# A change to a kernel

A Trainium2 kernel in raw Bass. Each change is traced through the code before it is run; then its result is given, and at the end why.

## The inputs

From the reference program:

~~~python
kernel_name = 'mk_dlrm_tower_d1_rec_r8_7e53a9'
~~~

The reference program's inputs, by name, type and shape:

~~~text
dense_ctx: float32 [1024, 16]
ids: int32 [1024, 32]
tbl_0: float32 [1250, 16]
tbl_1: float32 [1000, 16]
tbl_2: float32 [1000, 16]
tbl_3: float32 [12500, 16]
tbl_4: float32 [12500, 16]
tbl_5: float32 [1250, 16]
tbl_6: float32 [1000, 16]
tbl_7: float32 [12500, 16]
tbl_8: float32 [12500, 16]
tbl_9: float32 [1250, 16]
tbl_10: float32 [125000, 16]
tbl_11: float32 [1000, 16]
tbl_12: float32 [1250, 16]
tbl_13: float32 [125000, 16]
tbl_14: float32 [1250, 16]
tbl_15: float32 [125000, 16]
tbl_16: float32 [1250, 16]
tbl_17: float32 [125000, 16]
tbl_18: float32 [125000, 16]
tbl_19: float32 [125000, 16]
tbl_20: float32 [1000, 16]
tbl_21: float32 [1000, 16]
tbl_22: float32 [12500, 16]
tbl_23: float32 [1000, 16]
tbl_24: float32 [1250, 16]
tbl_25: float32 [1250, 16]
tbl_26: float32 [1000, 16]
tbl_27: float32 [12500, 16]
tbl_28: float32 [1000, 16]
tbl_29: float32 [1000, 16]
tbl_30: float32 [125000, 16]
tbl_31: float32 [1250, 16]
W_top1: float32 [208, 512]
b_top1: float32 [512]
W_top2: float32 [512, 256]
b_top2: float32 [256]
W_top3: float32 [256, 1]
L0_rec_W0: float32 [32, 32, 64]
L0_rec_W1: float32 [32, 64, 64]
L0_rec_W2: float32 [32, 64, 64]
~~~

## The kernel

This version passes the check below.

~~~python
from contextlib import ExitStack
import numpy as np
import concourse.bass as bass
from concourse import mybir
F32 = mybir.dt.float32
I32 = mybir.dt.int32
ALU = mybir.AluOpType
ACT = mybir.ActivationFunctionType
BATCH, FIELDS, DIM, HID = 1024, 32, 16, 64
P128 = 128
QUAD = 32
TILES = BATCH // P128
DPP = 4
PPT = DIM // DPP
PAIRS = TILES * PPT
COLS = DPP * P128
CHUNK = COLS // 2
ROT = P128 // FIELDS
L1_FULL = FIELDS // 2 // ROT
L1_TILES = L1_FULL + 1
WHEEL = FIELDS + FIELDS // 2
MT = FIELDS // 4
GROUP = 4
GROUPS = 2 * MT // GROUP
TPC = FIELDS // PPT
TOP1, TOP2 = 512, 256
M1, M2 = TOP1 // P128, TOP2 // P128
HALF = BATCH // 2
def build_program(nc, dense_t, ids, tables, w0_fwd, w0_bwd, w1_cin, w2_cin,
                  w_top1_z, w_top1_dense, b_top1, w_top2, b_top2, w_top3, y_out):
    ctx = ExitStack()
    with ctx:
        def sb(name, shape, dt=F32):
            return ctx.enter_context(nc.sbuf_tensor(name, shape, dt))
        def pb(name, shape):
            return ctx.enter_context(nc.psum_tensor(name, shape, F32))
        def sem(name):
            return ctx.enter_context(nc.semaphore(name))
        ids_sb = sb("ids_sb", [P128, FIELDS], I32)
        rows = sb("rows", [P128, FIELDS, DIM])
        rows4 = sb("rows4", [P128, DIM, 4, FIELDS])
        ident = sb("ident", [P128, P128])
        x4 = sb("x4", [P128, 2, COLS])
        rot = sb("rot", [P128, 2, L1_TILES, COLS])
        z1 = sb("z1", [P128, 2, L1_TILES, COLS])
        xb = sb("xb", [P128, PPT, MT, COLS])
        z = sb("z", [P128, GROUPS, GROUP, COLS])
        r = [sb(f"r{n}", [P128, PPT, CHUNK]) for n in (1, 2, 3)]
        zacc = [sb(f"zacc{n}", [P128, CHUNK]) for n in (1, 2, 3)]
        zsum = [sb(f"zsum{n}", [P128, BATCH]) for n in (1, 2, 3)]
        w0_sb = sb("w0_sb", [P128, L1_TILES, HID])
        w0b_sb = sb("w0b_sb", [P128, L1_FULL, HID])
        w1_sb = sb("w1_sb", [P128, 2 * MT, HID])
        w2_sb = sb("w2_sb", [P128, 2 * MT, HID])
        wt1_sb = sb("wt1_sb", [P128, 3, TOP1])
        wt1d_sb = sb("wt1d_sb", [DIM, TOP1])
        wt2_sb = sb("wt2_sb", [P128, M1, TOP2])
        wt3_sb = sb("wt3_sb", [P128, M2])
        bt1_sb = sb("bt1_sb", [P128, M1])
        bt2_sb = sb("bt2_sb", [P128, M2])
        dense_sb = sb("dense_sb", [DIM, BATCH])
        h1 = xb[:, 0, :, :].rearrange("p (h m) n -> p h m n", h=2)
        h2 = xb[:, 1, 0:2 * M2, :].rearrange("p (h m) n -> p h m n", h=2)
        y_sb = xb[0:1, 2, 0:2, :].rearrange("p h n -> p (h n)")
        wheel = nc.dram_tensor("wheel", (2, WHEEL, COLS), F32, kind="Internal").ap()
        xk = [pb(f"xk{n}", [P128, 2, COLS]) for n in (2, 3)]
        acc = [pb(f"acc{n}", [P128, COLS]) for n in range(2)]
        turned = pb("turned", [P128, COLS])
        tower = pb("tower", [P128, COLS])
        h1_ps = [xk[0][:, 0, :], xk[0][:, 1, :], xk[1][:, 0, :], xk[1][:, 1, :]]
        h2_ps = [acc[0][:, :], acc[1][:, :]]
        y_ps = [turned[0:1, :], tower[0:1, :]]
        ids_loaded = [sem(f"ids_loaded{c}") for c in range(PPT)]
        gathered = [sem(f"gathered{c}") for c in range(PPT)]
        gather_let_go = sem("gather_let_go")
        ident_zero, ident_ready = sem("ident_zero"), sem("ident_ready")
        cin_w_loaded = [sem("w0_loaded"), sem("w1_loaded"), sem("w2_loaded")]
        w0_ready = sem("w0_ready")
        tower_loaded = sem("tower_loaded")
        rows_spread = sem("rows_spread")
        pair_turned = sem("pair_turned")
        x4_ready = sem("x4_ready")
        wheel_stored = [sem(f"wheel_stored{s}") for s in range(2)]
        rot_loaded = [sem(f"rot_loaded{s}") for s in range(2)]
        xb_loaded = [sem(f"xb_loaded{s}") for s in range(PPT)]
        z1_ready = sem("z1_ready")
        l1_done = sem("l1_done")
        z_ready = [sem("z2_ready"), sem("z3_ready")]
        z_used = [sem("z2_used"), sem("z3_used")]
        r_ready = [sem(f"r{n}_ready") for n in (1, 2, 3)]
        xk_ready = [sem("xk2_ready"), sem("xk3_ready")]
        summed = [sem(f"summed{n}") for n in (1, 2, 3)]
        h1_done, h1_ready = sem("h1_done"), sem("h1_ready")
        h2_done, h2_ready = sem("h2_done"), sem("h2_ready")
        y_done, y_ready, y_stored = sem("y_done"), sem("y_ready"), sem("y_stored")
        def wait(eng, s, value):
            if not isinstance(value, int) or value > 0:
                eng.wait_ge(s, value)
        def in_range(t):
            return not isinstance(t, int) or 0 <= t < PAIRS
        def steps(eng, step, last):
            for tile in range(2):
                for j in range(PPT):
                    step(tile, j)
            with eng.Fori(2, last + 1) as tile:
                for j in range(PPT):
                    step(tile, j)
            for tile in range(last + 1, TILES + 2):
                for j in range(PPT):
                    step(tile, j)
        block = ctx.enter_context(nc.Block())
        @block.sync
        def _(sp):
            def load_ids(tile, c):
                sp.dma_start(ids_sb[:, TPC * c:TPC * (c + 1)],
                             ids[bass.ts(tile, P128), TPC * c:TPC * (c + 1)]).then_inc(ids_loaded[c], 16)
            for c in range(PPT):
                load_ids(0, c)
            sp.dma_start(w0_sb[:, 0:L1_FULL, :], w0_fwd[:, 0:L1_FULL, :]).then_inc(cin_w_loaded[0], 16)
            sp.dma_start(w0_sb[0:FIELDS, L1_FULL, :], w0_fwd[0:FIELDS, L1_FULL, :]).then_inc(cin_w_loaded[0], 16)
            sp.dma_start(w0b_sb[:, :, :], w0_bwd).then_inc(cin_w_loaded[0], 16)
            sp.dma_start(w1_sb[:, :, :], w1_cin).then_inc(cin_w_loaded[1], 16)
            sp.dma_start(w2_sb[:, :, :], w2_cin).then_inc(cin_w_loaded[2], 16)
            for dst, src in ((wt1_sb[:, :, :], w_top1_z), (wt1d_sb[:, :], w_top1_dense), (wt2_sb[:, :, :], w_top2),
                             (wt3_sb[:, :], w_top3), (bt1_sb[:, :], b_top1), (bt2_sb[:, :], b_top2),
                             (dense_sb[:, :], dense_t)):
                sp.dma_start(dst, src).then_inc(tower_loaded, 16)
            def step(tile, j):
                t = PPT * tile + j
                if in_range(t):
                    sp.wait_ge(x4_ready, t + 1)
                    wait(sp, z1_ready, 2 * (t - 2) + 2)
                    sp.dma_start(wheel[j % 2], x4[0:WHEEL, j % 2, :]).then_inc(wheel_stored[j % 2], 16)
                u = t - 1
                if in_range(u):
                    s, slot = (j - 1) % PPT, (j - 1) % 2
                    wait(sp, z_ready[1], GROUPS * (u - 4) + GROUPS)
                    for v in range(MT):
                        row = FIELDS * (v % 4) + 4 * v
                        sp.dma_start(xb[:, s, v, :],
                                     x4[row:row + 4, slot, :].unsqueeze(1).broadcast_to([4, QUAD, COLS]))\
                            .then_inc(xb_loaded[s], 16)
                if in_range(t):
                    slot = j % 2
                    sp.wait_ge(wheel_stored[slot], 16 * (2 * tile + j // 2 + 1))
                    for k in range(L1_FULL):
                        src = wheel[slot, ROT * k:, :]
                        src = bass.AP(src.tensor, src.offset, [[COLS, ROT], [COLS, FIELDS], [1, COLS]])
                        sp.dma_start(rot[:, slot, k, :], src).then_inc(rot_loaded[slot], 16)
                    sp.dma_start(rot[0:FIELDS, slot, L1_FULL, :], wheel[slot, ROT * L1_FULL:, :])\
                        .then_inc(rot_loaded[slot], 16)
                c = (j + 2) % PPT
                nxt = tile + (1 if j < 2 else 2)
                if not isinstance(nxt, int) or nxt < TILES:
                    sp.wait_ge(gathered[c], 16 * TPC * nxt)
                    load_ids(nxt, c)
            for c in range(2):
                sp.wait_ge(gathered[c], 16 * TPC)
                load_ids(1, c)
            steps(sp, step, TILES - 3)
            sp.wait_ge(y_ready, 2)
            sp.dma_start(y_out, y_sb).then_inc(y_stored, 16)
            sp.wait_ge(y_stored, 16)
        @block.gpsimd
        def _(pool):
            def gather(tile, c):
                pool.wait_ge(ids_loaded[c], 16 * (tile + 1))
                wait(pool, rows_spread, tile)
                pool.sem_inc(gather_let_go, 1)
                for n in range(TPC * c, TPC * (c + 1)):
                    pool.indirect_dma_start(
                        out=rows[:, n, :], out_offset=None, in_=tables[n],
                        in_offset=bass.IndirectOffsetOnAxis(ap=ids_sb[:, n:n + 1], axis=0),
                    ).then_inc(gathered[c], 16)
            def dim_sum(n, tile, jj):
                if jj == 0:
                    return
                pool.wait_ge(r_ready[n], PPT * tile + jj + 1)
                wait(pool, summed[n], 4 * tile + jj - 1)
                first = r[n][:, 0, :] if jj == 1 else zacc[n][:, :]
                pool.tensor_tensor(zacc[n][:, :], first, r[n][:, jj, :], ALU.add).then_inc(summed[n], 1)
                if jj == PPT - 1:
                    pool.wait_ge(summed[n], 4 * tile + jj)
                    pool.tensor_tensor(zsum[n][:, bass.ts(tile, P128)], zacc[n][:, 0:P128],
                                       zacc[n][:, P128:CHUNK], ALU.add).then_inc(summed[n], 1)
            for c in range(PPT):
                gather(0, c)
            pool.memset(ident[:, :], 0.0).then_inc(ident_zero, 1)
            pool.wait_ge(ident_zero, 1)
            pool.affine_select(out=ident[:, :], in_=ident[:, :], compare_op=ALU.not_equal, fill=1.0, base=0,
                               pattern=[[-1, P128]], channel_multiplier=1).then_inc(ident_ready, 1)
            def step(tile, j):
                t = PPT * tile + j - 1
                if in_range(t):
                    slot = (j - 1) % 2
                    pool.wait_ge(rot_loaded[slot], 16 * L1_TILES * (2 * tile + (j - 1) // 2 + 1))
                    pool.wait_ge(x4_ready, t + 1)
                    wait(pool, l1_done, t - 1)
                    pool.tensor_tensor(z1[:, slot, 0:L1_FULL, :],
                                       x4[:, slot, :].unsqueeze(1).broadcast_to([P128, L1_FULL, COLS]),
                                       rot[:, slot, 0:L1_FULL, :], ALU.mult).then_inc(z1_ready, 1)
                    pool.tensor_tensor(z1[0:FIELDS, slot, L1_FULL, :], x4[0:FIELDS, slot, :],
                                       rot[0:FIELDS, slot, L1_FULL, :], ALU.mult).then_inc(z1_ready, 1)
                if not isinstance(tile, int) or tile + 1 < TILES:
                    gather(tile + 1, j)
                for n in range(3):
                    lag = 4 + n
                    i, jj = tile + (j - lag) // PPT, (j - lag) % PPT
                    if not isinstance(i, int) or 0 <= i < TILES:
                        dim_sum(n, i, jj)
            steps(pool, step, TILES - 2)
        @block.scalar
        def _(act):
            def spread_rows(tile):
                for c in range(PPT):
                    act.wait_ge(gathered[c], 16 * TPC * (tile + 1))
                wait(act, pair_turned, PPT * tile)
                src = rows[:, :, :].rearrange("p m d -> p d m").unsqueeze(2).broadcast_to([P128, DIM, 4, FIELDS])
                nc.scalar.activation(rows4[:, :, :, :], src, ACT.Copy).then_inc(rows_spread, 1)
            def relu(n, t, tile, jj, done, done_at, bank):
                act.wait_ge(done, done_at)
                wait(act, summed[n], 4 * (tile - 1) + max(jj, 1))
                nc.scalar.activation(r[n][:, jj, :], acc[bank][:, 0:CHUNK], ACT.Relu).then_inc(r_ready[n], 1)
            def spread(n, t, jj):
                act.wait_ge(r_ready[n], t + 1)
                wait(act, z_ready[n], GROUPS * t)
                for u in range(2):
                    for c in range(2):
                        cols = slice(CHUNK * c, CHUNK * (c + 1))
                        if u == 0:
                            for q in (0, 2):
                                last = nc.scalar.activation(
                                    xk[n][QUAD * q:QUAD * (q + 2), u, cols], r[n][HID * c:HID * (c + 1), jj, :], ACT.Copy)
                        else:
                            for q in range(4):
                                k0 = HID * c + QUAD * ((q + u) % 2)
                                last = nc.scalar.activation(
                                    xk[n][QUAD * q:QUAD * (q + 1), u, cols], r[n][k0:k0 + QUAD, jj, :], ACT.Copy)
                    last.then_inc(xk_ready[n], 1)
            spread_rows(0)
            def step(tile, j):
                p = PPT * tile + j
                t = p - 2
                if in_range(t):
                    relu(0, t, tile + (j - 2) // PPT, (j - 2) % PPT, l1_done, t + 1, (3 * j) % 2)
                if in_range(p):
                    slot = j % 2
                    act.wait_ge(pair_turned, p + 1)
                    wait(act, z1_ready, 2 * (p - 2) + 2)
                    wait(act, rot_loaded[slot], 16 * L1_TILES * (2 * tile + j // 2))
                    back = (j - 2) % PPT
                    wait(act, xb_loaded[back], 16 * MT * (tile + (1 if j >= 2 else 0)))
                    nc.scalar.activation(x4[:, slot, :], turned[:, :], ACT.Copy).then_inc(x4_ready, 1)
                if in_range(t):
                    spread(0, t, (j - 2) % PPT)
                t = p - 3
                if in_range(t):
                    relu(1, t, tile + (j - 3) // PPT, (j - 3) % PPT, z_used[0], GROUPS * (t + 1), (3 * j + 1) % 2)
                    spread(1, t, (j - 3) % PPT)
                if j == PPT - 1 and (not isinstance(tile, int) or tile + 1 < TILES):
                    spread_rows(tile + 1)
                t = p - 4
                if in_range(t):
                    relu(2, t, tile - 1, j, z_used[1], GROUPS * (t + 1), (3 * j + 2) % 2)
            steps(act, step, TILES - 2)
            act.wait_ge(tower_loaded, 16 * 7)
            for half in range(2):
                for m in range(M1):
                    act.wait_ge(h1_done, M1 * half + m + 1)
                    nc.scalar.activation(h1[:, half, m, :], h1_ps[m], ACT.Relu, bias=bt1_sb[:, m:m + 1])\
                        .then_inc(h1_ready, 1)
            for half in range(2):
                for m in range(M2):
                    act.wait_ge(h2_done, M2 * half + m + 1)
                    nc.scalar.activation(h2[:, half, m, :], h2_ps[m], ACT.Relu, bias=bt2_sb[:, m:m + 1])\
                        .then_inc(h2_ready, 1)
            for half in range(2):
                act.wait_ge(y_done, half + 1)
                nc.scalar.activation(y_sb[:, HALF * half:HALF * (half + 1)], y_ps[half], ACT.Copy).then_inc(y_ready, 1)
        @block.vector
        def _(dve):
            dve.wait_ge(cin_w_loaded[0], 48)
            for lo, hi, a in ((QUAD, 2 * QUAD, 0), (2 * QUAD, P128, 0), (0, P128, 1)):
                b = L1_FULL if a else 1
                nc.vector.tensor_tensor(w0_sb[lo:hi, a:b, :], w0_sb[lo:hi, a:b, :], w0b_sb[lo:hi, a:b, :],
                                        ALU.add).then_inc(w0_ready, 1)
            def products(n, t, s, tile_s):
                dve.wait_ge(xb_loaded[s], 16 * MT * (tile_s + 1))
                for g in range(GROUPS):
                    u, v0 = g // 2, GROUP * (g % 2)
                    if g % 2 == 0:
                        dve.wait_ge(xk_ready[n], 2 * t + u + 1)
                    if n == 0 and isinstance(t, int) and t == 1:
                        dve.wait_ge(z_used[0], g + 1)
                    elif n == 0:
                        wait(dve, z_used[1], GROUPS * (t - 2) + g + 1)
                    elif not (isinstance(t, int) and t == PAIRS - 1):
                        dve.wait_ge(z_used[0], GROUPS * (t + 1) + g + 1)
                    else:
                        dve.wait_ge(z_used[1], GROUPS * (t - 1) + g + 1)
                    nc.vector.tensor_tensor(z[:, g, :, :], xb[:, s, v0:v0 + GROUP, :],
                                            xk[n][:, u, :].unsqueeze(1).broadcast_to([P128, GROUP, COLS]),
                                            ALU.mult).then_inc(z_ready[n], 1)
            def step(tile, j):
                t = PPT * tile + j - 3
                if in_range(t):
                    products(0, t, (j - 3) % PPT, tile + (j - 3) // PPT)
                t = PPT * tile + j - 4
                if in_range(t):
                    products(1, t, j, tile - 1)
            steps(dve, step, TILES - 1)
        @block.tensor
        def _(pe):
            pe.wait_ge(ident_ready, 1)
            def layer1(t, slot, bank):
                pe.wait_ge(z1_ready, 2 * t + 2)
                wait(pe, r_ready[1], t - 1)
                for k in range(L1_TILES):
                    rows_k = P128 if k < L1_FULL else FIELDS
                    for c in range(2):
                        last = nc.tensor.matmul(acc[bank][HID * c:HID * (c + 1), 0:CHUNK], w0_sb[0:rows_k, k, :],
                                                z1[0:rows_k, slot, k, CHUNK * c:CHUNK * (c + 1)],
                                                start=k == 0, stop=k == L1_TILES - 1)
                last.then_inc(l1_done, 1)
            def layer(n, t, w, bank):
                for g in range(GROUPS):
                    pe.wait_ge(z_ready[n], GROUPS * t + g + 1)
                    for v in range(GROUP):
                        k = GROUP * g + v
                        for c in range(2):
                            last = nc.tensor.matmul(acc[bank][HID * c:HID * (c + 1), 0:CHUNK], w[:, k, :],
                                                    z[:, g, v, CHUNK * c:CHUNK * (c + 1)],
                                                    start=k == 0, stop=k == 2 * MT - 1)
                    last.then_inc(z_used[n], 1)
            def step(tile, j):
                p = PPT * tile + j
                t = p - 2
                if in_range(t):
                    if isinstance(t, int) and t == 0:
                        pe.wait_ge(w0_ready, 3)
                    layer1(t, j % 2, (3 * j) % 2)
                if in_range(p):
                    pe.wait_ge(rows_spread, tile + 1)
                    wait(pe, x4_ready, p)
                    for d in range(DPP):
                        last = nc.tensor.transpose(turned[:, P128 * d:P128 * (d + 1)],
                                                   rows4[:, DPP * j + d, :, :].rearrange("p g m -> p (g m)"), ident[:, :])
                    last.then_inc(pair_turned, 1)
                t = p - 3
                if in_range(t):
                    if isinstance(t, int) and t == 0:
                        pe.wait_ge(cin_w_loaded[1], 16)
                        pe.wait_ge(cin_w_loaded[2], 16)
                    wait(pe, r_ready[2], t - 1)
                    layer(0, t, w1_sb, (3 * j + 1) % 2)
                t = p - 4
                if in_range(t):
                    pe.wait_ge(r_ready[0], t + 3 if not isinstance(t, int) else min(t + 3, PAIRS))
                    if isinstance(t, int) and t == PAIRS - 1:
                        pe.wait_ge(r_ready[2], t)
                    layer(1, t, w2_sb, (3 * j + 2) % 2)
            steps(pe, step, TILES - 1)
            pe.wait_ge(tower_loaded, 16 * 7)
            for half in range(2):
                cols = slice(HALF * half, HALF * (half + 1))
                for n in range(3):
                    pe.wait_ge(summed[n], 4 * (TILES // 2) * (half + 1))
                for m in range(M1):
                    if half == 0:
                        pe.wait_ge(z_ready[m // 2], GROUPS * PAIRS)
                    else:
                        pe.wait_ge(h1_ready, m + 1)
                    ms = slice(P128 * m, P128 * (m + 1))
                    nc.tensor.matmul(h1_ps[m], wt1d_sb[:, ms], dense_sb[:, cols], start=True, stop=False)
                    for n in range(3):
                        last = nc.tensor.matmul(h1_ps[m], wt1_sb[:, n, ms], zsum[n][:, cols], start=False, stop=n == 2)
                    last.then_inc(h1_done, 1)
            for half in range(2):
                for m in range(M2):
                    if half == 0:
                        pe.wait_ge(r_ready[2], PAIRS)
                    else:
                        pe.wait_ge(h2_ready, m + 1)
                    for k in range(M1):
                        pe.wait_ge(h1_ready, M1 * half + k + 1)
                        last = nc.tensor.matmul(h2_ps[m], wt2_sb[:, k, P128 * m:P128 * (m + 1)], h1[:, half, k, :],
                                                start=k == 0, stop=k == M1 - 1)
                    last.then_inc(h2_done, 1)
            pe.wait_ge(x4_ready, PAIRS)
            for half in range(2):
                for k in range(M2):
                    pe.wait_ge(h2_ready, M2 * half + k + 1)
                    last = nc.tensor.matmul(y_ps[half], wt3_sb[:, k:k + 1], h2[:, half, k, :], start=k == 0, stop=k == M2 - 1)
                last.then_inc(y_done, 1)
def rotated(w):
    m = np.arange(FIELDS)[None, :, None]
    s = np.arange(ROT)[:, None, None] + ROT * np.arange(L1_TILES)[None, None, :]
    other = (m + s) % FIELDS
    fwd = w[m, other].reshape(P128, L1_TILES, HID)
    bwd = w[other, m].reshape(P128, L1_TILES, HID)[:, :L1_FULL]
    return np.ascontiguousarray(fwd), np.ascontiguousarray(bwd)
def interleaved(w):
    q = np.arange(4)[:, None, None, None]
    hh = np.arange(QUAD)[None, :, None, None]
    u = np.arange(2)[None, None, :, None]
    v = np.arange(MT)[None, None, None, :]
    out = w[4 * v + q, QUAD * ((q + u) % 2) + hh]
    return np.ascontiguousarray(out.reshape(P128, 2 * MT, HID))
def kernel(**inputs):
    import concourse.bacc as bacc
    from concourse.bass_utils import run_bass_kernel_spmd
    a = {k: np.asarray(v) for k, v in inputs.items()}
    w0_fwd, w0_bwd = rotated(a["L0_rec_W0"])
    z_rows = a["W_top1"][0:3 * HID].reshape(3, HID, TOP1).transpose(1, 0, 2)
    arrays = {
        "dense_t": np.ascontiguousarray(a["dense_ctx"].T),
        "ids": a["ids"],
        "w0_fwd": w0_fwd, "w0_bwd": w0_bwd,
        "w1_cin": interleaved(a["L0_rec_W1"]), "w2_cin": interleaved(a["L0_rec_W2"]),
        "w_top1_z": np.ascontiguousarray(np.concatenate([z_rows, z_rows], axis=0)),
        "w_top1_dense": np.ascontiguousarray(a["W_top1"][3 * HID:]),
        "b_top1": np.ascontiguousarray(a["b_top1"].reshape(M1, P128).T),
        "w_top2": np.ascontiguousarray(a["W_top2"].reshape(M1, P128, TOP2).transpose(1, 0, 2)),
        "b_top2": np.ascontiguousarray(a["b_top2"].reshape(M2, P128).T),
        "w_top3": np.ascontiguousarray(a["W_top3"].reshape(M2, P128).T),
    }
    for n in range(FIELDS):
        arrays[f"tbl_{n}"] = a[f"tbl_{n}"]
    nc = bacc.Bacc("TRN2", target_bir_lowering=False, num_devices=1)
    aps = {k: nc.dram_tensor(k, v.shape, mybir.dt.from_np(v.dtype), kind="ExternalInput").ap()
           for k, v in arrays.items()}
    y = nc.dram_tensor("y", (1, BATCH), F32, kind="ExternalOutput").ap()
    build_program(nc, aps["dense_t"], aps["ids"], [aps[f"tbl_{n}"] for n in range(FIELDS)],
                  aps["w0_fwd"], aps["w0_bwd"], aps["w1_cin"], aps["w2_cin"], aps["w_top1_z"],
                  aps["w_top1_dense"], aps["b_top1"], aps["w_top2"], aps["b_top2"], aps["w_top3"], y)
    result = run_bass_kernel_spmd(nc, [arrays], core_ids=[0])
    return result.results[0]["y"].reshape(BATCH, 1)
~~~

## The check

Each version is built for the chip and then run in the instruction-level simulator with its race detector on. The run must end, and the outputs must be finite and agree with the reference within bounds. A version can fail by a data race, a semaphore race, a deadlock, NaN or inf, wrong values, a read of memory that it has not written, or a refusal by the build. The simulator fills memory that was never written with NaN and refuses most reads of bytes that still belong to an earlier tile. The race detector takes semaphore waits and drains, with what follows from them, as order. Queue order serves between TensorE's matmuls and transposes, except in the row-tile case below; on another engine it does not order a compute instruction's write after an earlier compute instruction's read, whatever the distance. It also counts as data races, when nothing orders them, two engines on one PSUM bank and 32-partition quadrant, reads included; two matmuls from different row tiles of one tiling mode into one bank and quadrant; and two Pool instructions in which different Q7 cores both read or both write the same 16 partitions, the cores being counted from each operand's start partition. A wait on an engine's compute instruction covers its earlier compute instructions. Most reads of SBUF or PSUM bytes last written under another tensor's name are refused, padding included.

## Change 1, to the kernel above

~~~diff
--- before.py
+++ after.py
@@ -6,6 +6,7 @@
 I32 = mybir.dt.int32
 ALU = mybir.AluOpType
 ACT = mybir.ActivationFunctionType
+SUMS = 5
 BATCH, FIELDS, DIM, HID = 1024, 32, 16, 64
 P128 = 128
 QUAD = 32
@@ -19,6 +20,7 @@
 L1_FULL = FIELDS // 2 // ROT
 L1_TILES = L1_FULL + 1
 WHEEL = FIELDS + FIELDS // 2
+DVE_PAIRS = PPT
 MT = FIELDS // 4
 GROUP = 4
 GROUPS = 2 * MT // GROUP
@@ -27,7 +29,7 @@
 M1, M2 = TOP1 // P128, TOP2 // P128
 HALF = BATCH // 2
 def build_program(nc, dense_t, ids, tables, w0_fwd, w0_bwd, w1_cin, w2_cin,
-                  w_top1_z, w_top1_dense, b_top1, w_top2, b_top2, w_top3, y_out):
+                  w_top1, b_top1, w_top2, b_top2, w_top3, y_out):
     ctx = ExitStack()
     with ctx:
         def sb(name, shape, dt=F32):
@@ -45,20 +47,20 @@
         z1 = sb("z1", [P128, 2, L1_TILES, COLS])
         xb = sb("xb", [P128, PPT, MT, COLS])
         z = sb("z", [P128, GROUPS, GROUP, COLS])
-        r = [sb(f"r{n}", [P128, PPT, CHUNK]) for n in (1, 2, 3)]
-        zacc = [sb(f"zacc{n}", [P128, CHUNK]) for n in (1, 2, 3)]
-        zsum = [sb(f"zsum{n}", [P128, BATCH]) for n in (1, 2, 3)]
+        r12 = sb("r12", [P128, PPT, COLS])
+        r3 = sb("r3", [HID, PPT, COLS])
+        r = [r12[0:HID, :, :], r12[HID:P128, :, :], r3[:, :, :]]
+        zacc = [sb("zacc12", [P128, COLS]), sb("zacc3", [HID, COLS])]
+        zsum = [sb("zsum12", [P128, BATCH]), sb("zsum3d", [HID + DIM, BATCH])]
         w0_sb = sb("w0_sb", [P128, L1_TILES, HID])
         w0b_sb = sb("w0b_sb", [P128, L1_FULL, HID])
         w1_sb = sb("w1_sb", [P128, 2 * MT, HID])
         w2_sb = sb("w2_sb", [P128, 2 * MT, HID])
-        wt1_sb = sb("wt1_sb", [P128, 3, TOP1])
-        wt1d_sb = sb("wt1d_sb", [DIM, TOP1])
+        wt1_sb = sb("wt1_sb", [P128, 2, TOP1])
         wt2_sb = sb("wt2_sb", [P128, M1, TOP2])
         wt3_sb = sb("wt3_sb", [P128, M2])
         bt1_sb = sb("bt1_sb", [P128, M1])
         bt2_sb = sb("bt2_sb", [P128, M2])
-        dense_sb = sb("dense_sb", [DIM, BATCH])
         h1 = xb[:, 0, :, :].rearrange("p (h m) n -> p h m n", h=2)
         h2 = xb[:, 1, 0:2 * M2, :].rearrange("p (h m) n -> p h m n", h=2)
         y_sb = xb[0:1, 2, 0:2, :].rearrange("p h n -> p (h n)")
@@ -69,7 +71,7 @@
         tower = pb("tower", [P128, COLS])
         h1_ps = [xk[0][:, 0, :], xk[0][:, 1, :], xk[1][:, 0, :], xk[1][:, 1, :]]
         h2_ps = [acc[0][:, :], acc[1][:, :]]
-        y_ps = [turned[0:1, :], tower[0:1, :]]
+        y_ps = [turned[0:1, :], tower[QUAD:QUAD + 1, :]]
         ids_loaded = [sem(f"ids_loaded{c}") for c in range(PPT)]
         gathered = [sem(f"gathered{c}") for c in range(PPT)]
         gather_let_go = sem("gather_let_go")
@@ -89,7 +91,7 @@
         z_used = [sem("z2_used"), sem("z3_used")]
         r_ready = [sem(f"r{n}_ready") for n in (1, 2, 3)]
         xk_ready = [sem("xk2_ready"), sem("xk3_ready")]
-        summed = [sem(f"summed{n}") for n in (1, 2, 3)]
+        summed = [sem("summed12"), sem("summed3")]
         h1_done, h1_ready = sem("h1_done"), sem("h1_ready")
         h2_done, h2_ready = sem("h2_done"), sem("h2_ready")
         y_done, y_ready, y_stored = sem("y_done"), sem("y_ready"), sem("y_stored")
@@ -121,34 +123,36 @@
             sp.dma_start(w0b_sb[:, :, :], w0_bwd).then_inc(cin_w_loaded[0], 16)
             sp.dma_start(w1_sb[:, :, :], w1_cin).then_inc(cin_w_loaded[1], 16)
             sp.dma_start(w2_sb[:, :, :], w2_cin).then_inc(cin_w_loaded[2], 16)
-            for dst, src in ((wt1_sb[:, :, :], w_top1_z), (wt1d_sb[:, :], w_top1_dense), (wt2_sb[:, :, :], w_top2),
-                             (wt3_sb[:, :], w_top3), (bt1_sb[:, :], b_top1), (bt2_sb[:, :], b_top2),
-                             (dense_sb[:, :], dense_t)):
+            for dst, src in ((wt1_sb[:, 0, :], w_top1[0:P128, :]), (wt1_sb[0:HID + DIM, 1, :], w_top1[P128:, :]),
+                             (wt2_sb[:, :, :], w_top2), (wt3_sb[:, :], w_top3), (bt1_sb[:, :], b_top1),
+                             (bt2_sb[:, :], b_top2), (zsum[1][HID:HID + DIM, :], dense_t)):
                 sp.dma_start(dst, src).then_inc(tower_loaded, 16)
+            def spread_fields(t, tile, jj):
+                wait(sp, z_ready[1], GROUPS * (t - 4) + GROUPS)
+                for q in range(4):
+                    src = wheel[jj % 2, q:, :]
+                    src = bass.AP(src.tensor, src.offset, [[0, QUAD], [4 * COLS, MT], [1, COLS]])
+                    sp.dma_start(xb[QUAD * q:QUAD * (q + 1), jj, :, :], src).then_inc(xb_loaded[jj], 16)
             def step(tile, j):
                 t = PPT * tile + j
+                slot = j % 2
                 if in_range(t):
                     sp.wait_ge(x4_ready, t + 1)
+                    wait(sp, rot_loaded[slot], 16 * ROT * (2 * tile + j // 2))
+                    wait(sp, xb_loaded[(j - 2) % PPT], 16 * 4 * (tile + (1 if j >= 2 else 0)))
+                    sp.dma_start(wheel[slot], x4[0:WHEEL, slot, :]).then_inc(wheel_stored[slot], 16)
                     wait(sp, z1_ready, 2 * (t - 2) + 2)
-                    sp.dma_start(wheel[j % 2], x4[0:WHEEL, j % 2, :]).then_inc(wheel_stored[j % 2], 16)
-                u = t - 1
-                if in_range(u):
-                    s, slot = (j - 1) % PPT, (j - 1) % 2
-                    wait(sp, z_ready[1], GROUPS * (u - 4) + GROUPS)
-                    for v in range(MT):
-                        row = FIELDS * (v % 4) + 4 * v
-                        sp.dma_start(xb[:, s, v, :],
-                                     x4[row:row + 4, slot, :].unsqueeze(1).broadcast_to([4, QUAD, COLS]))\
-                            .then_inc(xb_loaded[s], 16)
-                if in_range(t):
-                    slot = j % 2
                     sp.wait_ge(wheel_stored[slot], 16 * (2 * tile + j // 2 + 1))
-                    for k in range(L1_FULL):
-                        src = wheel[slot, ROT * k:, :]
-                        src = bass.AP(src.tensor, src.offset, [[COLS, ROT], [COLS, FIELDS], [1, COLS]])
-                        sp.dma_start(rot[:, slot, k, :], src).then_inc(rot_loaded[slot], 16)
-                    sp.dma_start(rot[0:FIELDS, slot, L1_FULL, :], wheel[slot, ROT * L1_FULL:, :])\
-                        .then_inc(rot_loaded[slot], 16)
+                    for g in range(ROT):
+                        tiles = L1_TILES if g == 0 else L1_FULL
+                        src = wheel[slot, g:, :]
+                        src = bass.AP(src.tensor, src.offset, [[COLS, FIELDS], [ROT * COLS, tiles], [1, COLS]])
+                        sp.dma_start(rot[FIELDS * g:FIELDS * (g + 1), slot, 0:tiles, :], src)\
+                            .then_inc(rot_loaded[slot], 16)
+                if isinstance(t, int) and t < PPT:
+                    spread_fields(t, tile, j)
+                elif in_range(t - 1) and not (isinstance(t, int) and t == PPT):
+                    spread_fields(t - 1, tile + (j - 1) // PPT, (j - 1) % PPT)
                 c = (j + 2) % PPT
                 nxt = tile + (1 if j < 2 else 2)
                 if not isinstance(nxt, int) or nxt < TILES:
@@ -165,7 +169,7 @@
         def _(pool):
             def gather(tile, c):
                 pool.wait_ge(ids_loaded[c], 16 * (tile + 1))
-                wait(pool, rows_spread, tile)
+                wait(pool, rows_spread, PPT * tile)
                 pool.sem_inc(gather_let_go, 1)
                 for n in range(TPC * c, TPC * (c + 1)):
                     pool.indirect_dma_start(
@@ -175,25 +179,32 @@
             def dim_sum(n, tile, jj):
                 if jj == 0:
                     return
-                pool.wait_ge(r_ready[n], PPT * tile + jj + 1)
-                wait(pool, summed[n], 4 * tile + jj - 1)
-                first = r[n][:, 0, :] if jj == 1 else zacc[n][:, :]
-                pool.tensor_tensor(zacc[n][:, :], first, r[n][:, jj, :], ALU.add).then_inc(summed[n], 1)
+                t = PPT * tile + jj
+                out, zs = (r12, zsum[0]) if n == 0 else (r3, zsum[1][0:HID, :])
+                pool.wait_ge(r_ready[n + 1], t + 1)
+                wait(pool, summed[n], SUMS * tile + jj - 1)
+                first = out[:, 0, :] if jj == 1 else zacc[n][:, :]
+                pool.tensor_tensor(zacc[n][:, :], first, out[:, jj, :], ALU.add).then_inc(summed[n], 1)
                 if jj == PPT - 1:
-                    pool.wait_ge(summed[n], 4 * tile + jj)
-                    pool.tensor_tensor(zsum[n][:, bass.ts(tile, P128)], zacc[n][:, 0:P128],
-                                       zacc[n][:, P128:CHUNK], ALU.add).then_inc(summed[n], 1)
-            for c in range(PPT):
-                gather(0, c)
+                    pool.wait_ge(summed[n], SUMS * tile + 3)
+                    pool.tensor_tensor(zacc[n][:, 0:CHUNK], zacc[n][:, 0:CHUNK], zacc[n][:, CHUNK:COLS], ALU.add)\
+                        .then_inc(summed[n], 1)
+                    pool.wait_ge(summed[n], SUMS * tile + 4)
+                    pool.tensor_tensor(zs[:, bass.ts(tile, P128)], zacc[n][:, 0:P128], zacc[n][:, P128:CHUNK], ALU.add)\
+                        .then_inc(summed[n], 1)
             pool.memset(ident[:, :], 0.0).then_inc(ident_zero, 1)
             pool.wait_ge(ident_zero, 1)
             pool.affine_select(out=ident[:, :], in_=ident[:, :], compare_op=ALU.not_equal, fill=1.0, base=0,
                                pattern=[[-1, P128]], channel_multiplier=1).then_inc(ident_ready, 1)
+            for c in range(PPT):
+                gather(0, c)
             def step(tile, j):
                 t = PPT * tile + j - 1
-                if in_range(t):
+                if in_range(t) and not (isinstance(t, int) and t < DVE_PAIRS):
                     slot = (j - 1) % 2
-                    pool.wait_ge(rot_loaded[slot], 16 * L1_TILES * (2 * tile + (j - 1) // 2 + 1))
+                    if isinstance(t, int) and t == DVE_PAIRS:
+                        pool.wait_ge(z1_ready, 2 * DVE_PAIRS)
+                    pool.wait_ge(rot_loaded[slot], 16 * ROT * (2 * tile + (j - 1) // 2 + 1))
                     pool.wait_ge(x4_ready, t + 1)
                     wait(pool, l1_done, t - 1)
                     pool.tensor_tensor(z1[:, slot, 0:L1_FULL, :],
@@ -203,8 +214,8 @@
                                        rot[0:FIELDS, slot, L1_FULL, :], ALU.mult).then_inc(z1_ready, 1)
                 if not isinstance(tile, int) or tile + 1 < TILES:
                     gather(tile + 1, j)
-                for n in range(3):
-                    lag = 4 + n
+                for n in range(2):
+                    lag = 5 + n
                     i, jj = tile + (j - lag) // PPT, (j - lag) % PPT
                     if not isinstance(i, int) or 0 <= i < TILES:
                         dim_sum(n, i, jj)
@@ -215,53 +226,50 @@
                 for c in range(PPT):
                     act.wait_ge(gathered[c], 16 * TPC * (tile + 1))
                 wait(act, pair_turned, PPT * tile)
-                src = rows[:, :, :].rearrange("p m d -> p d m").unsqueeze(2).broadcast_to([P128, DIM, 4, FIELDS])
-                nc.scalar.activation(rows4[:, :, :, :], src, ACT.Copy).then_inc(rows_spread, 1)
-            def relu(n, t, tile, jj, done, done_at, bank):
+                for jj in range(PPT):
+                    dims = slice(DPP * jj, DPP * (jj + 1))
+                    src = rows[:, :, dims].rearrange("p m d -> p d m").unsqueeze(2).broadcast_to([P128, DPP, 4, FIELDS])
+                    nc.scalar.activation(rows4[:, dims, :, :], src, ACT.Copy).then_inc(rows_spread, 1)
+            def relu(n, tile, jj, done, done_at, bank):
                 act.wait_ge(done, done_at)
-                wait(act, summed[n], 4 * (tile - 1) + max(jj, 1))
-                nc.scalar.activation(r[n][:, jj, :], acc[bank][:, 0:CHUNK], ACT.Relu).then_inc(r_ready[n], 1)
+                wait(act, summed[n // 2], SUMS * (tile - 1) + max(jj, 1))
+                for c in range(2):
+                    last = nc.scalar.activation(r[n][:, jj, CHUNK * c:CHUNK * (c + 1)],
+                                                acc[bank][HID * c:HID * (c + 1), 0:CHUNK], ACT.Relu)
+                last.then_inc(r_ready[n], 1)
             def spread(n, t, jj):
                 act.wait_ge(r_ready[n], t + 1)
                 wait(act, z_ready[n], GROUPS * t)
-                for u in range(2):
-                    for c in range(2):
-                        cols = slice(CHUNK * c, CHUNK * (c + 1))
-                        if u == 0:
-                            for q in (0, 2):
-                                last = nc.scalar.activation(
-                                    xk[n][QUAD * q:QUAD * (q + 2), u, cols], r[n][HID * c:HID * (c + 1), jj, :], ACT.Copy)
-                        else:
-                            for q in range(4):
-                                k0 = HID * c + QUAD * ((q + u) % 2)
-                                last = nc.scalar.activation(
-                                    xk[n][QUAD * q:QUAD * (q + 1), u, cols], r[n][k0:k0 + QUAD, jj, :], ACT.Copy)
-                    last.then_inc(xk_ready[n], 1)
+                for q in (0, 2):
+                    last = nc.scalar.activation(xk[n][QUAD * q:QUAD * (q + 2), 0, :], r[n][:, jj, :], ACT.Copy)
+                last.then_inc(xk_ready[n], 1)
+                for q in range(4):
+                    k0 = QUAD * ((q + 1) % 2)
+                    last = nc.scalar.activation(xk[n][QUAD * q:QUAD * (q + 1), 1, :], r[n][k0:k0 + QUAD, jj, :], ACT.Copy)
+                last.then_inc(xk_ready[n], 1)
             spread_rows(0)
             def step(tile, j):
                 p = PPT * tile + j
                 t = p - 2
                 if in_range(t):
-                    relu(0, t, tile + (j - 2) // PPT, (j - 2) % PPT, l1_done, t + 1, (3 * j) % 2)
+                    relu(0, tile + (j - 2) // PPT, (j - 2) % PPT, l1_done, t + 1, (3 * j) % 2)
+                    spread(0, t, (j - 2) % PPT)
+                t = p - 3
+                if in_range(t):
+                    relu(1, tile + (j - 3) // PPT, (j - 3) % PPT, z_used[0], GROUPS * (t + 1), (3 * j + 1) % 2)
                 if in_range(p):
                     slot = j % 2
                     act.wait_ge(pair_turned, p + 1)
                     wait(act, z1_ready, 2 * (p - 2) + 2)
-                    wait(act, rot_loaded[slot], 16 * L1_TILES * (2 * tile + j // 2))
-                    back = (j - 2) % PPT
-                    wait(act, xb_loaded[back], 16 * MT * (tile + (1 if j >= 2 else 0)))
+                    wait(act, wheel_stored[slot], 16 * (2 * tile + j // 2))
                     nc.scalar.activation(x4[:, slot, :], turned[:, :], ACT.Copy).then_inc(x4_ready, 1)
                 if in_range(t):
-                    spread(0, t, (j - 2) % PPT)
-                t = p - 3
-                if in_range(t):
-                    relu(1, t, tile + (j - 3) // PPT, (j - 3) % PPT, z_used[0], GROUPS * (t + 1), (3 * j + 1) % 2)
                     spread(1, t, (j - 3) % PPT)
                 if j == PPT - 1 and (not isinstance(tile, int) or tile + 1 < TILES):
                     spread_rows(tile + 1)
                 t = p - 4
                 if in_range(t):
-                    relu(2, t, tile - 1, j, z_used[1], GROUPS * (t + 1), (3 * j + 2) % 2)
+                    relu(2, tile - 1, j, z_used[1], GROUPS * (t + 1), (3 * j + 2) % 2)
             steps(act, step, TILES - 2)
             act.wait_ge(tower_loaded, 16 * 7)
             for half in range(2):
@@ -301,7 +309,19 @@
                     nc.vector.tensor_tensor(z[:, g, :, :], xb[:, s, v0:v0 + GROUP, :],
                                             xk[n][:, u, :].unsqueeze(1).broadcast_to([P128, GROUP, COLS]),
                                             ALU.mult).then_inc(z_ready[n], 1)
+            def first_products(t, slot):
+                dve.wait_ge(rot_loaded[slot], 16 * ROT * (t // 2 + 1))
+                dve.wait_ge(x4_ready, t + 1)
+                wait(dve, l1_done, t - 1)
+                nc.vector.tensor_tensor(z1[:, slot, 0:L1_FULL, :],
+                                        x4[:, slot, :].unsqueeze(1).broadcast_to([P128, L1_FULL, COLS]),
+                                        rot[:, slot, 0:L1_FULL, :], ALU.mult).then_inc(z1_ready, 1)
+                nc.vector.tensor_tensor(z1[0:FIELDS, slot, L1_FULL, :], x4[0:FIELDS, slot, :],
+                                        rot[0:FIELDS, slot, L1_FULL, :], ALU.mult).then_inc(z1_ready, 1)
             def step(tile, j):
+                t = PPT * tile + j - 1
+                if isinstance(t, int) and 0 <= t < DVE_PAIRS:
+                    first_products(t, (j - 1) % 2)
                 t = PPT * tile + j - 3
                 if in_range(t):
                     products(0, t, (j - 3) % PPT, tile + (j - 3) // PPT)
@@ -339,20 +359,20 @@
                     if isinstance(t, int) and t == 0:
                         pe.wait_ge(w0_ready, 3)
                     layer1(t, j % 2, (3 * j) % 2)
+                t = p - 3
+                if in_range(t):
+                    if isinstance(t, int) and t == 0:
+                        pe.wait_ge(cin_w_loaded[1], 16)
+                        pe.wait_ge(cin_w_loaded[2], 16)
+                    wait(pe, r_ready[2], t - 1)
+                    layer(0, t, w1_sb, (3 * j + 1) % 2)
                 if in_range(p):
-                    pe.wait_ge(rows_spread, tile + 1)
+                    pe.wait_ge(rows_spread, p + 1)
                     wait(pe, x4_ready, p)
                     for d in range(DPP):
                         last = nc.tensor.transpose(turned[:, P128 * d:P128 * (d + 1)],
                                                    rows4[:, DPP * j + d, :, :].rearrange("p g m -> p (g m)"), ident[:, :])
                     last.then_inc(pair_turned, 1)
-                t = p - 3
-                if in_range(t):
-                    if isinstance(t, int) and t == 0:
-                        pe.wait_ge(cin_w_loaded[1], 16)
-                        pe.wait_ge(cin_w_loaded[2], 16)
-                    wait(pe, r_ready[2], t - 1)
-                    layer(0, t, w1_sb, (3 * j + 1) % 2)
                 t = p - 4
                 if in_range(t):
                     pe.wait_ge(r_ready[0], t + 3 if not isinstance(t, int) else min(t + 3, PAIRS))
@@ -363,18 +383,17 @@
             pe.wait_ge(tower_loaded, 16 * 7)
             for half in range(2):
                 cols = slice(HALF * half, HALF * (half + 1))
-                for n in range(3):
-                    pe.wait_ge(summed[n], 4 * (TILES // 2) * (half + 1))
+                for n in range(2):
+                    pe.wait_ge(summed[n], SUMS * (TILES // 2) * (half + 1))
                 for m in range(M1):
                     if half == 0:
                         pe.wait_ge(z_ready[m // 2], GROUPS * PAIRS)
                     else:
                         pe.wait_ge(h1_ready, m + 1)
                     ms = slice(P128 * m, P128 * (m + 1))
-                    nc.tensor.matmul(h1_ps[m], wt1d_sb[:, ms], dense_sb[:, cols], start=True, stop=False)
-                    for n in range(3):
-                        last = nc.tensor.matmul(h1_ps[m], wt1_sb[:, n, ms], zsum[n][:, cols], start=False, stop=n == 2)
-                    last.then_inc(h1_done, 1)
+                    nc.tensor.matmul(h1_ps[m], wt1_sb[:, 0, ms], zsum[0][:, cols], start=True, stop=False)
+                    nc.tensor.matmul(h1_ps[m], wt1_sb[0:HID + DIM, 1, ms], zsum[1][:, cols], start=False, stop=True)\
+                        .then_inc(h1_done, 1)
             for half in range(2):
                 for m in range(M2):
                     if half == 0:
@@ -387,11 +406,12 @@
                                                 start=k == 0, stop=k == M1 - 1)
                     last.then_inc(h2_done, 1)
             pe.wait_ge(x4_ready, PAIRS)
-            for half in range(2):
-                for k in range(M2):
+            for k in range(M2):
+                for half in range(2):
                     pe.wait_ge(h2_ready, M2 * half + k + 1)
                     last = nc.tensor.matmul(y_ps[half], wt3_sb[:, k:k + 1], h2[:, half, k, :], start=k == 0, stop=k == M2 - 1)
-                last.then_inc(y_done, 1)
+                    if k == M2 - 1:
+                        last.then_inc(y_done, 1)
 def rotated(w):
     m = np.arange(FIELDS)[None, :, None]
     s = np.arange(ROT)[:, None, None] + ROT * np.arange(L1_TILES)[None, None, :]
@@ -411,14 +431,12 @@
     from concourse.bass_utils import run_bass_kernel_spmd
     a = {k: np.asarray(v) for k, v in inputs.items()}
     w0_fwd, w0_bwd = rotated(a["L0_rec_W0"])
-    z_rows = a["W_top1"][0:3 * HID].reshape(3, HID, TOP1).transpose(1, 0, 2)
     arrays = {
         "dense_t": np.ascontiguousarray(a["dense_ctx"].T),
         "ids": a["ids"],
         "w0_fwd": w0_fwd, "w0_bwd": w0_bwd,
         "w1_cin": interleaved(a["L0_rec_W1"]), "w2_cin": interleaved(a["L0_rec_W2"]),
-        "w_top1_z": np.ascontiguousarray(np.concatenate([z_rows, z_rows], axis=0)),
-        "w_top1_dense": np.ascontiguousarray(a["W_top1"][3 * HID:]),
+        "w_top1": a["W_top1"],
         "b_top1": np.ascontiguousarray(a["b_top1"].reshape(M1, P128).T),
         "w_top2": np.ascontiguousarray(a["W_top2"].reshape(M1, P128, TOP2).transpose(1, 0, 2)),
         "b_top2": np.ascontiguousarray(a["b_top2"].reshape(M2, P128).T),
@@ -431,7 +449,7 @@
            for k, v in arrays.items()}
     y = nc.dram_tensor("y", (1, BATCH), F32, kind="ExternalOutput").ap()
     build_program(nc, aps["dense_t"], aps["ids"], [aps[f"tbl_{n}"] for n in range(FIELDS)],
-                  aps["w0_fwd"], aps["w0_bwd"], aps["w1_cin"], aps["w2_cin"], aps["w_top1_z"],
-                  aps["w_top1_dense"], aps["b_top1"], aps["w_top2"], aps["b_top2"], aps["w_top3"], y)
+                  aps["w0_fwd"], aps["w0_bwd"], aps["w1_cin"], aps["w2_cin"], aps["w_top1"],
+                  aps["b_top1"], aps["w_top2"], aps["b_top2"], aps["w_top3"], y)
     result = run_bass_kernel_spmd(nc, [arrays], core_ids=[0])
     return result.results[0]["y"].reshape(BATCH, 1)
~~~

### Trace

**Step 1. The hunks in order.**
- Constants: `SUMS = 5` and `DVE_PAIRS = PPT` (4) are new. The signature takes one `w_top1`.
- SBUF: `r12` and `r3` replace three `r` tensors, `zacc` and `zsum` become two each, and `wt1d_sb` and `dense_sb` go.
- PSUM: `y_ps[1]` moves to `tower[QUAD:QUAD + 1, :]`. `summed` has two semaphores.
- SP: dense rows go into `zsum[1][64:80]`. `spread_fields` fills `xb` from `wheel` with 4 DMAs. `rot` is filled with 4 DMAs, and the `wheel` store gets two new waits.
- Pool: `rows_spread` is counted in fours, `dim_sum` has five adds per tile, the identity is built before the gathers, and pairs 0..3 leave the z1 work.
- ACT: `spread_rows` is four instructions, `relu` writes two halves, `spread` is shortened, and relu/spread/x4 are reordered.
- DVE: `first_products` handles pairs 0..3.
- PE: layer 2 comes before the transposes, the first top layer has two matmuls, and the y loop is interchanged.
- Host: `w_top1` is passed whole.

**Step 2. New constants and operands.** `FIELDS=32`, `ROT=4`, `L1_FULL=4`, `L1_TILES=5`, `MT=8`, `GROUPS=4`, `PPT=4`. `r12[HID:P128]` starts at partition 64. The Pool adds on `r3` and `zacc3` use partitions 0..63 for both inputs and output. The K=80 matmul starts both operands at partition 0, and its rows are 64 of `zs` plus 16 of dense, all written. `W_top1` rows 128..207 are 80 rows, which matches `wt1_sb[0:HID + DIM, 1, :]`. `tower[32:33]` starts on a quadrant. Nothing here is refused.

**Step 3. Are the `rot` source bounds and layout right?** For g=0 the last row is 31 + 4·4 = 47, inside `WHEEL` = 48. For g=3 it is 3 + 31 + 12 = 46. Partition 32g+m, tile k receives field (m+g+4k), the same placement as `src = wheel[slot, ROT * k:, :]` gave. The layout holds.

**Step 4. Is `wheel` rewritten under a reader?** At t=2 (j=2, slot 0) SP waits `rot_loaded[0] >= 16*4*1 = 64`, which is the four rot loads of pair 0, and `xb_loaded[0] >= 16*4*1 = 64`, which is the four xb loads of pair 0. At t=4 the counts are `rot_loaded[0] >= 128` and `xb_loaded[2] >= 64`. These producers agree with their counts: each pair adds 64 to its rot semaphore and 64 to its xb semaphore. Both waits precede the store, so this is ordered.

**Step 5. Is every pair spread exactly once?** Pairs 0..3 are spread at t=0..3. At t=4 neither branch runs. At t=5 pair 4 is spread, at tile 2, j=0 pair 7 is (tile 1, jj 3), and at t=32 pair 31. Each call issues `for q in range(4)`, with `.then_inc(xb_loaded[jj], 16)`, so one pair contributes 64 to `xb_loaded[jj]`. Before the change the loop ran `for v in range(MT)`, contributing 128.

**Step 6. Who waits on `xb_loaded`?** The old waits were in ACT before the x4 copy (removed, replaced by `wheel_stored`) and in DVE's `products`:

`dve.wait_ge(xb_loaded[s], 16 * MT * (tile_s + 1))`

The DVE hunk begins lower down, at the `nc.vector.tensor_tensor(z[:, g, :, :]` context line, and adds only `first_products` and its call. No hunk lies between it and the ACT hunk that could touch this wait, so the line stands unchanged. For pair 0 it reads `xb_loaded[0] >= 16*8*1 = 128`. After pair 0 is spread the semaphore holds 64.

**Step 7. Can a later spread supply the other 64?** The next increments of `xb_loaded[0]` come from pair 4, issued at t=5. There `spread_fields` first executes `wait(sp, z_ready[1], GROUPS * (t - 4) + GROUPS)`, that is `z_ready[1] >= 4`. Those increments come only from `products(1, 0, ...)`, which DVE issues at p=4, after `products(0, 0, ...)` at p=3 in its own queue. DVE is held at the 128 wait at p=3. The cycle is DVE → `xb_loaded[0]` → SP pair 4 → `z_ready[1]` → DVE. No other instruction increments `xb_loaded`.

**Step 8. Does everything up to that wait run?** DVE at p=1 and p=2 does `first_products(0,0)` and `(1,1)`, with `rot_loaded` at 64 each. At p=3 it does pair 2, waiting `l1_done >= 1`. PE gives that at p=2 after `z1_ready >= 2` and `w0_ready >= 3`. Then `products(0, 0, 0, 0)` blocks. PE at p=3 finishes layer 1 of pair 1 into bank 1, then waits for `z_ready[0] >= 1` in `layer(0, 0, ...)`. ACT at p=3 passes `relu(0, ...)` for pair 1, then `spread(0, 1, 1)` waits `z_ready[0] >= 4`. Pair 3 is therefore never copied to x4, and SP stops at t=3 on `x4_ready >= 4`. So even pair 4's own wait is not reached, and the block tightens rather than loosens.

**Step 9. Could a race be met in that prefix?** `relu(0)` of pair 0 reads acc[0] after `l1_done >= 1`, while layer 1 of pair 1 writes acc[1], a different bank. `turned` is rewritten after `x4_ready >= p`. x4 slot 0 for p=2 is overwritten after `z1_ready >= 2` and `wheel_stored[0] >= 16`, so both readers are done, and xb no longer reads x4. `rot` slot 0 is refilled for t=2 after `z1_ready >= 2`. z1 slot 0 for pair 2 is rewritten after `l1_done >= 1`. The gathers of tile 1 wait `rows_spread >= 4`, which follows all four copies. The identity has its own semaphore wait between memset and select, and the PE waits for `ident_ready`. The xk writes of pair 0 precede any reader. No unordered pair turns up.

**Step 10. Remaining places.** `dim_sum` counts 0..4 per tile reach 5, matching `SUMS`, and `relu` waits `SUMS*(tile-1)+max(jj,1)` follow the add that read slot jj. The swapped y loop puts the two halves in different banks, `turned` and `tower`. None of it is reached.

**Step 11. Weighing.** The wait in step 6 asks 128 of a semaphore that can hold only 64 before DVE itself moves. It is certain on every schedule and comes at the first layer-2 pair, with no race found earlier and nothing for the build to refuse. The forecast is a hang with DVE on `xb_loaded[0]`, PE and ACT on `z_ready[0]`, and SP on `x4_ready`.

Verdict before the run: it deadlocks (chance of passing: 2 in 100).

### Result

The version deadlocked.

~~~text
DeadlockException: Deadlock detected!
simulate(): machine quiescent with 48 timeline(s) still parked — deadlock:
  core 0 I-116: parked on SemWait { wait: SyncWait { sync_type: semaphore, id: 118, ant_name: Some("x4_ready"), wait_mode: sem_ge_imm, wait_value: Some(4), wait_reg: None }, receive_overhead_ns: 0 }
  core 0 I-1204: parked on SemWait { wait: SyncWait { sync_type: semaphore, id: 129, ant_name: Some("z2_ready"), wait_mode: sem_ge_imm, wait_value: Some(4), wait_reg: None }, receive_overhead_ns: 8 }
  core 0 I-1832: parked on SemWait { wait: SyncWait { sync_type: semaphore, id: 123, ant_name: Some("xb_loaded0"), wait_mode: sem_ge_imm, wait_value: Some(128), wait_reg: None }, receive_overhead_ns: 11 }
[cut]
~~~

## Trying a fix

Step 6 found it: I-1832 is parked on `xb_loaded0` for 128, the unchanged `16 * MT`, while the four DMAs of `spread_fields` supply 64. I-1204 (`z2_ready`, 4) and I-116 (`x4_ready`, 4) are the waits of step 8. The rest is cut.

~~~diff
--- before.py
+++ after.py
@@ -294,5 +294,5 @@
                                         ALU.add).then_inc(w0_ready, 1)
             def products(n, t, s, tile_s):
-                dve.wait_ge(xb_loaded[s], 16 * MT * (tile_s + 1))
+                dve.wait_ge(xb_loaded[s], 16 * 4 * (tile_s + 1))
                 for g in range(GROUPS):
                     u, v0 = g // 2, GROUP * (g % 2)
~~~

`products` now asks for 64 per pair, exactly the four increments of 16, and SP already counts the same semaphore that way. The next spread into a slot follows `z_ready[1]`, so no later increment can fill the count early. The new risk is everything that the hang hid: the Pool takeover at pair 4, five sums per tile and the interchanged output loop. Their counts agree on recounting, so a pass is likely. Chance of passing: 88 in 100.

The patched version passed the check.

The patched version passes, which confirms the count of 64 and, in the simulator, the code behind the hang, the Pool takeover at pair 4 included. It was not run on a chip. The patch cures the fault: DVE waits for the full completion of the four DMAs that fill a pair's slot. It adds no order and gives up no part of the change. The run tests the hunks together and proves none alone.

## Why change 1 failed

The deciding rule comes from the code: a semaphore wait must ask for a count that its producers can deliver before the waiter moves.

Before the change the same line was right, because `for v in range(MT)` issued eight DMAs per pair, and the line counted in `MT`.

A chip would hang too (not run): the Trainium skill, "Debugging Trainium Hangs", gives unsatisfiable semaphore waits as a usual cause of a hang.

The trace in hindsight. The forecast of the trace was right, and steps 5 to 7 decided it. Step 8 named the stalls of PE, ACT and SP, and the message shows its waits of SP and ACT; PE's wait is not among the printed lines. Beyond the deadlock itself, the first run shows only that nothing stopped the program before this point. The places of step 10, unreached then, were reached in the patched version, which passed.

To carry over. When a change alters how far a semaphore is raised per round, by DMAs or by an engine, find every wait on that semaphore on every engine, unchanged lines included, and recompute each threshold against the new increment total.
